# A change to a kernel

A Trainium2 kernel in raw Bass. Each change is traced through the code before it is run; then its result is given, and at the end why.

## The inputs

From the reference program:

~~~python
kernel_name = 'mk_vit_tower_d1_tok_img256_r4_bc3f97'
~~~

The reference program's inputs, by name, type and shape:

~~~text
x: float32 [16, 3, 224, 224]
L0_tok_ln1_g: float32 [192]
L0_tok_ln1_b: float32 [192]
L0_tok_W1: float32 [192, 64]
L0_tok_b1: float32 [64]
L0_tok_ln2_g: float32 [64]
L0_tok_ln2_b: float32 [64]
L0_tok_Wp1: float32 [64, 64]
L0_tok_bp1: float32 [64]
L0_tok_lnp_g: float32 [64]
L0_tok_lnp_b: float32 [64]
L0_tok_Wp2: float32 [64, 64]
L0_tok_bp2: float32 [64]
L0_attn_f_in_w: float32 [128, 64]
L0_attn_f_conv_w: float32 [64, 2]
L0_attn_f_conv_b: float32 [64]
L0_attn_f_xproj_w: float32 [48, 64]
L0_attn_f_dt_w: float32 [64, 16]
L0_attn_f_dt_b: float32 [64]
L0_attn_f_A_log: float32 [64, 16]
L0_attn_f_D: float32 [64]
L0_attn_f_out_w: float32 [64, 64]
L0_attn_r_in_w: float32 [128, 64]
L0_attn_r_conv_w: float32 [64, 2]
L0_attn_r_conv_b: float32 [64]
L0_attn_r_xproj_w: float32 [48, 64]
L0_attn_r_dt_w: float32 [64, 16]
L0_attn_r_dt_b: float32 [64]
L0_attn_r_A_log: float32 [64, 16]
L0_attn_r_D: float32 [64]
L0_attn_r_out_w: float32 [64, 64]
L0_ffn_router_w: float32 [8, 64]
L0_ffn_w1: float32 [8, 64, 64]
L0_ffn_b1: float32 [8, 64]
L0_ffn_w2: float32 [8, 64, 64]
L0_ffn_b2: float32 [8, 64]
~~~

## The kernel

This version passes the check below. Parts that the changes do not touch are left out, as marked.

~~~python
import numpy as np
import concourse.bass as bass
from concourse import mybir
from contextlib import ExitStack
F32 = mybir.dt.float32
BF16 = mybir.dt.bfloat16
ALU = mybir.AluOpType
ACT = mybir.ActivationFunctionType
AX_X = mybir.AxisListType.X
B, CH, IMG, PATCH = 16, 3, 224, 8
D = 64
NT = (IMG // PATCH) ** 2
COPIES = 3
L = COPIES * NT
NF = CH * PATCH * PATCH
NS = 16
NR = 16
NE = 8
EPS = 1e-5
PAIRS = B // 2
KF = NF // 2
HT = NT // 2
TC = NT + 1
TP = TC + 1
TH = TP // 2
DB = 8
NJ = D // DB
TILES = 2 * NJ
QJ = 4
NQ = TILES // QJ
CK = 294
NCK = L // CK
TT = 98
NTT = CK // TT
PACK = [
# ... lines 36 to 47 left out
AT, NW = {}, 0
# ... lines 49 to 51 left out
def vit_tower(nc, x, wpack, out):
    with ExitStack() as top:
        def sem(name):
            return top.enter_context(nc.semaphore(name))
        ps = top.enter_context(nc.psum_tensor("ps", [128, 8, 512], F32))
        wsb = top.enter_context(nc.sbuf_tensor("wsb", [128, NW], F32))
        h_d = nc.dram_tensor("h_d", (PAIRS + 1, 128, NT), F32, kind="Internal").ap()
        hn_d = nc.dram_tensor("hn_d", (PAIRS + 1, 128, TP), F32, kind="Internal").ap()
        h2_d = nc.dram_tensor("h2_d", (PAIRS + 2, 128, L), F32, kind="Internal").ap()
        def w(name):
            at, rows, cols = AT[name]
            return wsb[0:rows, at:at + cols]
        def w3(name, n):
            return w(name).rearrange("p (a b) -> p a b", a=n)
        w1c = top.enter_context(nc.sbuf_tensor("w1c", [KF, 2, D], F32))
        wp1g = top.enter_context(nc.sbuf_tensor("wp1g", [128, 128], F32))
        wp2c = top.enter_context(nc.sbuf_tensor("wp2c", [128, 128], F32))
        vecs = top.enter_context(nc.sbuf_tensor("vecs", [128, 8], F32))
        c0c, bp1c, bp2c = vecs[:, 0:1], vecs[:, 1:2], vecs[:, 2:3]
        v_c0, v_bp1, v_eps = vecs[:, 3:4], vecs[:, 4:5], vecs[:, 5:6]
        wconv = top.enter_context(nc.sbuf_tensor("wconv", [128, 2, D], F32))
        aneg = top.enter_context(nc.sbuf_tensor("aneg", [128, TILES], F32))
        selbc = top.enter_context(nc.sbuf_tensor("selbc", [96, QJ, 128], BF16))
        selcb = top.enter_context(nc.sbuf_tensor("selcb", [80, 8, 128], BF16))
# ... lines 76 to 79 left out
def tokenize(nc, ps, sem, w, w3, x, wpack, wsb, h_d, hn_d, h2_d, w1c, wp1g, wp2c, cols, wconv, aneg, selbc, selcb):
    c0c, bp1c, bp2c, v_c0, v_bp1, v_eps = cols
    with ExitStack() as ctx:
        def sb(name, shape, dt=F32):
            return ctx.enter_context(nc.sbuf_tensor(name, shape, dt))
# ... lines 85 to 90 left out
        unit = {n: [sb(f"{n}{h}", [128, HT]) for h in range(2)] for n in
                ("musq", "var1", "sd1", "rs1", "yc", "sq2", "sd2", "rs2", "tok", "sq3", "sd3", "rs3", "t3", "act",
                 "hs", "sq4", "sd4", "rs4")}
# ... lines 94 to 96 left out
        S = {n: [sem(f"t_{n}{h}") for h in range(2)] for n in
# ... lines 98 to 101 left out
        BY = {n: 16 if n in ("x_in", "h_out", "hn_out") else 1 for n in S}
        done = lambda i: i + 2
        last = lambda i: i + 1
        def images(h):
            return [(slice(64 * im, 64 * im + 64), slice(HT * im, HT * im + HT)) for im in range(2)]
        block = ctx.enter_context(nc.Block())
        @block.gpsimd
        def _(pool):
            for n in S:
                for h in range(2):
                    pool.sem_inc(S[n][h], BY[n])
        @block.sync
        def _(sp):
            sp.dma_start(wsb[:, :], wpack).then_inc(wload, 16)
            sp.wait_ge(zeroed, 1)
            sp.dma_start(h_d[0], zero[:, 0:NT]).then_inc(zstored, 16)
            sp.dma_start(hn_d[PAIRS], zero[:, 0:TP]).then_inc(zstored, 16)
            sp.dma_start(h2_d[PAIRS + 1], zero[:, :]).then_inc(zstored, 16)
            with sp.Fori(0, PAIRS) as i:
                for h in range(2):
                    sp.wait_ge(S["a_mm"][h], last(i))
                    sp.wait_ge(S["xsq"][h], last(i))
                    sp.wait_ge(S["sums"][h], last(i))
                    sp.dma_start(xin[h][:, :, :], x[i, h]).then_inc(S["x_in"][h], 16)
                for h in range(2):
                    sp.wait_ge(S["hs"][h], done(i))
                    sp.dma_start(h_d[i + 1, :, HT * h:HT * h + HT], unit["hs"][h][:, :]).then_inc(S["h_out"][h], 16)
                sp.wait_ge(S["ends"][0], done(i))
                sp.dma_start(hn_d[i], hns[:, :]).then_inc(S["hn_out"][0], 16)
            sp.wait_ge(zstored, 48)
            for h in range(2):
                sp.wait_ge(S["h_out"][h], 16 * done(PAIRS - 1))
            sp.wait_ge(S["hn_out"][0], 16 * done(PAIRS - 1))
# ... lines 135 to 198 left out
        def _(act):
            act.wait_ge(wload, 16)
            nc.scalar.activation(aneg[:, :], w("alog"), ACT.Exp).then_inc(su_act, 1)
            act.wait_ge(w_ready, 1)
            def square(i, h, name, src, bias=0.0):
                act.wait_ge(S[src[0]][h], done(i))
                nc.scalar.activation(unit[name][h][:, :], src[1], ACT.Square, bias=bias).then_inc(S[name][h], 1)
            def root(i, h, name, produced, src):
                act.wait_ge(S[produced][h], done(i))
                nc.scalar.activation(unit[name][h][:, :], src, ACT.Sqrt, bias=v_eps).then_inc(S[name][h], 1)
            with act.Fori(0, PAIRS) as i:
                for h in range(2):
                    act.wait_ge(S["x_in"][h], 16 * done(i))
                    act.wait_ge(S["sums"][h], last(i))
                    nc.scalar.activation(xsq[h][:, :, :], xin[h][:, :, :], ACT.Square).then_inc(S["xsq"][h], 1)
                for h in range(2):
                    square(i, h, "musq", ("stat_mm", bank(h, 1)))
                for h in range(2):
                    root(i, h, "sd1", "var1", unit["var1"][h][:, :])
                for h in range(2):
                    square(i, h, "sq2", ("yc", unit["yc"][h][:, :]), c0c)
                for h in range(2):
                    root(i, h, "sd2", "var2_mm", bank(h, 1))
                for h in range(2):
                    square(i, h, "sq3", ("u_mm", bank(h, 0)), bp1c)
                for h in range(2):
                    root(i, h, "sd3", "var3_mm", bank(h, 1))
                for h in range(2):
                    act.wait_ge(S["t3"][h], done(i))
                    nc.scalar.activation(unit["act"][h][:, :], unit["t3"][h][:, :], ACT.Silu, bias=w("bep"),
                                         scale=w("gp")).then_inc(S["act"][h], 1)
                for h in range(2):
                    square(i, h, "sq4", ("h_mm", bank(h, 0)), bp2c)
                    act.wait_ge(S["h_out"][h], 16 * last(i))
                    nc.scalar.activation(unit["hs"][h][:, :], bank(h, 2), ACT.Identity, bias=w("bp2"))\
                        .then_inc(S["hs"][h], 1)
                for h in range(2):
                    root(i, h, "sd4", "var4_mm", bank(h, 1))
# ... lines 237 to 252 left out
            nc.vector.tensor_copy(selcb[:, :, :].rearrange("p a b -> p (a b)"), w("selcb"))
# ... lines 254 to 307 left out
def mamba(nc, ps, sem, w, w3, h_d, hn_d, h2_d, wconv, aneg, selbc):
    with ExitStack() as ctx:
        def sb(name, shape, dt=F32):
            return ctx.enter_context(nc.sbuf_tensor(name, shape, dt))
# ... lines 312 to 326 left out
        osb = [sb(f"osb{k}", [128, HT]) for k in range(2)]
# ... lines 328 to 333 left out
        T = {n: sem("m_" + n) for n in per_tile}
        S = {n: sem("m_" + n) for n in per_image if n != "stk"}
        stk = [sem(f"m_stk{q}") for q in range(NQ)]
        q_used = [sem(f"m_q_used{q}") for q in range(NQ)]
        hfb_in, stored, ready = sem("hfb_in"), [sem(f"h2_stored{k}") for k in range(2)], sem("m_ready")
        READY = 2
        def tile(n, t):
            return n * TILES + (t + 3)
        def img(name, n, c):
            k = per_image[name]
            return n * k + (k + c)
        BX, BU, BY, BG = 0, 2, 4, 6
        def halves(bank):
            return ps[:, bank:bank + 2, 0:TH]
        def two(ap):
            return ap.rearrange("p (a b) -> p a b", a=2)
        def hi(ap):
            return ap.bitcast(BF16)[..., 1::2]
# ... lines 352 to 433 left out
            def finish(n, k, step):
                g = gate[k]
                if step == 0:
                    pool.wait_ge(S["yd_done"], img("yd_done", n, 1))
                    pool.wait_ge(S["out_mm"], img("out_mm", n, 0))
                    nc.gpsimd.tensor_tensor(fin[:, 0:TC], yall[:, 0, 0:TC], g[:, 0:TC], ALU.mult)\
                        .then_inc(S["e0_done"], 1)
                else:
                    at = TC + NT * (step - 1)
                    nc.gpsimd.tensor_tensor(yall[:, step, 1:TC], yall[:, step, 1:TC], g[:, 1:TC], ALU.mult)\
                        .then_inc(S["wg_done"], 1)
                    pool.wait_ge(S["e0_done"], img("e0_done", n, 1))
                    pool.wait_ge(S["wg_done"], img("wg_done", n, step))
                    nc.gpsimd.tensor_tensor(fin[:, at:at + NT], yall[:, step, 1:TC], fin[:, 1:TC], ALU.add)\
                        .then_inc(S["f_done"], 1)
# ... lines 449 to 483 left out
            def ahead_s(n, t):
                pe.wait_ge(T["da_done"], tile(n, t))
                bc(BX, t // QJ, t % QJ, 1, "s_bc")
            def rows_of(d, f, size):
                return hf[:, f:f + size] if d == 0 else hb[:, NT - f::-1][:, 0:size]
# ... lines 489 to 772 left out
def experts(nc, ps, sem, w, w3, h2_d, out, selcb, v_eps):
    UNITS = PAIRS * NCK
    G = NTT * 2
    with ExitStack() as ctx:
        def sb(name, shape, dt=F32):
            return ctx.enter_context(nc.sbuf_tensor(name, shape, dt))
        hx, xn, res, osb = ([sb(f"{n}{k}", [128, CK]) for k in range(2)] for n in ("hx", "xn", "res", "oute"))
        cparts = [sb(f"cparts{k}", [80, CK]) for k in range(2)]
        sq, sd, rs = sb("sqe", [128, CK]), sb("sde", [128, CK]), sb("rse", [128, CK])
        small = {n: sb("r_" + n, [TT, G, NE]) for n in
                 ("shift", "e", "p", "eq1", "key1", "sel1", "rest", "eq2", "key2", "sel2", "both", "comb")}
        one = {n: sb("r1_" + n, [TT, G]) for n in ("mx", "sum", "rsum", "m1", "k1", "m2", "k2", "den", "rden")}
        hid, scaled = ([sb(f"{n}{k}", [128, CK]) for k in range(2)] for n in ("hid", "hsc"))
        per_unit = dict(c_mm=1, sq=1, v_mm=1, sd=1, rs=1, xn=1, res=1, lg_mm=1, shift=1, e=1, route=21,
                        tr_mm=1, cb_hi=1, cb_mid=1, cb_lo=1, b_mm=8, h_mm=8, hid=8, scaled=8, l2_mm=8, o_done=1)
        S = {n: sem("e_" + n) for n in per_unit}
        hx_in = [sem(f"hx_in{k}") for k in range(2)]
        o_out = [sem(f"o_out{k}") for k in range(2)]
        ready = sem("e_ready")
        def unit(name, n, c):
            k = per_unit[name]
            return n * k + (2 * k + c)
        BC_, BV, BL, BB, BH, BO = 0, 1, 2, 3, 5, 7
        def hi(ap):
            return ap.bitcast(BF16)[..., 1::2]
        def wide(ap):
            return ap.unsqueeze(2).to_broadcast([TT, G, NE])
        block = ctx.enter_context(nc.Block())
        @block.sync
        def _(sp):
            def load(p, c, m, k):
                sp.wait_ge(S["res"], unit("res", m - 1, 0))
                sp.wait_ge(S["c_mm"], unit("c_mm", m - 1, 0))
                sp.dma_start(hx[k][:, :], h2_d[p + 1, :, bass.ds(c * CK, CK)] if type(c) is not int
                             else h2_d[p + 1, :, CK * c:CK * c + CK]).then_inc(hx_in[k], 16)
            sp.wait_ge(ready, 1)
            load(0, 0, 0, 0)
            load(0, 1, 1, 1)
            with sp.Fori(0, PAIRS) as p:
                for c in range(NCK):
                    n = p * NCK + c
                    if c + 2 < NCK:
                        load(p, c + 2, n + 2, c % 2)
                    else:
                        load(p + 1, c + 2 - NCK, n + 2, c % 2)
                    sp.wait_ge(S["o_done"], unit("o_done", n, 1))
                    sp.dma_start(out[p, :, CK * c:CK * c + CK], osb[c % 2][:, :]).then_inc(o_out[c % 2], 16)
            for k in range(2):
                sp.wait_ge(hx_in[k], 16 * (UNITS // 2 + 1))
                sp.wait_ge(o_out[k], 16 * (UNITS // 2 + 1))
        @block.gpsimd
        def _(pool):
            for n, k in per_unit.items():
                pool.sem_inc(S[n], 2 * k)
            for k in range(2):
                pool.sem_inc(o_out[k], 16)
            for k in range(2):
                nc.gpsimd.memset(cparts[k][:, :], 0.0)
            nc.gpsimd.drain().then_inc(ready, 1)
            def residual(m, k, loads):
                pool.wait_ge(hx_in[k], 16 * loads)
                pool.wait_ge(S["xn"], unit("xn", m, 1))
                pool.wait_ge(S["o_done"], unit("o_done", m - 1, 0))
                nc.gpsimd.tensor_tensor(res[k][:, :], hx[k][:, :], xn[k][:, :], ALU.add).then_inc(S["res"], 1)
            residual(0, 0, 1)
            with pool.Fori(0, UNITS // 2) as i:
                for k in range(2):
                    residual(i * 2 + (k + 1), 1 - k, i + 1 + k)
        @block.tensor
        def _(pe):
            def centre(m, k, loads):
                pe.wait_ge(hx_in[k], 16 * loads)
                pe.wait_ge(S["xn"], unit("xn", m, 0))
                nc.tensor.matmul(ps[:, BC_, 0:CK], w("cen"), hx[k][:, :], start=True, stop=True).then_inc(S["c_mm"], 1)
            def variance(m):
                pe.wait_ge(S["cb_lo"], unit("cb_lo", m, 0))
                pe.wait_ge(S["sq"], unit("sq", m, 1))
                nc.tensor.matmul(ps[:, BV, 0:CK], w("avg"), sq[:, :], start=True, stop=True).then_inc(S["v_mm"], 1)
            def logits(m, k):
                pe.wait_ge(S["xn"], unit("xn", m, 1))
                pe.wait_ge(S["shift"], unit("shift", m, 0))
                for t in range(NTT):
                    mm = nc.tensor.matmul(ps[0:TT, BL, 2 * NE * t:2 * NE * t + 2 * NE], xn[k][:, TT * t:TT * t + TT],
                                          w("router"), start=True, stop=True)
                mm.then_inc(S["lg_mm"], 1)
            def turn(m):
                pe.wait_ge(S["route"], unit("route", m, 21))
                pe.wait_ge(S["sd"], unit("sd", m, 1))
                for t in range(NTT):
                    mm = nc.tensor.transpose(ps[0:2 * NE, BV, TT * t:TT * t + TT],
                                             small["comb"][:, 2 * t:2 * t + 2, :].rearrange("p a b -> p (a b)"),
                                             w("ident"))
                mm.then_inc(S["tr_mm"], 1)
            def first(n, k, e):
                im, q = e // 4, e % 4
                rows = slice(64 * im, 64 * im + 64)
                if e == 0:
                    pe.wait_ge(S["cb_lo"], unit("cb_lo", n, 1))
                pe.wait_ge(S["scaled"], unit("scaled", n, e - 1))
                nc.tensor.matmul(ps[:, BB + e % 2, 0:CK], selcb[:, e, :], hi(cparts[k][:, :]),
                                 start=True, stop=True).then_inc(S["b_mm"], 1)
                pe.wait_ge(S["hid"], unit("hid", n, e - 1))
                nc.tensor.matmul(ps[:, BH + e % 2, 0:CK], w3("ew1", 4)[rows, q, :], xn[k][rows, :],
                                 start=True, stop=True).then_inc(S["h_mm"], 1)
            def second(n, k, e):
                im, q = e // 4, e % 4
                o = ps[64 * im:64 * im + 64, BO, 0:CK]
                if q == 0:
                    if im == 0:
                        pe.wait_ge(S["o_done"], unit("o_done", n, 0))
                    nc.tensor.matmul(o, w3("eb2", 2)[:, im, :], cparts[k][0:2 * NE, :], start=True, stop=False)
                pe.wait_ge(S["scaled"], unit("scaled", n, e + 1))
                nc.tensor.matmul(o, w3("ew2", 4)[:, q, :], scaled[e % 2][:, :], start=False, stop=(q == 3))\
                    .then_inc(S["l2_mm"], 1)
# ... lines 887 to 890 left out
            turn(0)
            with pe.Fori(0, UNITS // 2) as i:
                for k in range(2):
                    n = i * 2 + k
                    for e in range(8):
                        first(n, k, e)
                        if e == 0:
                            centre(n + 1, 1 - k, i + 1 + k)
                        if e == 1:
                            variance(n + 1)
                        if e == 3:
                            logits(n + 1, 1 - k)
                        if e == 7:
                            turn(n + 1)
                        if e > 0:
                            second(n, k, e - 1)
                    second(n, k, 7)
        @block.scalar
        def _(act):
            def square(m):
                act.wait_ge(S["c_mm"], unit("c_mm", m, 1))
                act.wait_ge(S["v_mm"], unit("v_mm", m, 0))
                nc.scalar.activation(sq[:, :], ps[:, BC_, 0:CK], ACT.Square).then_inc(S["sq"], 1)
            def root(m):
                act.wait_ge(S["v_mm"], unit("v_mm", m, 1))
                act.wait_ge(S["rs"], unit("rs", m, 0))
                nc.scalar.activation(sd[:, :], ps[:, BV, 0:CK], ACT.Sqrt, bias=v_eps).then_inc(S["sd"], 1)
            def exponent(m):
                act.wait_ge(S["shift"], unit("shift", m, 1))
                act.wait_ge(S["route"], unit("route", m, 0))
                nc.scalar.activation(small["e"][:, :, :], small["shift"][:, :, :], ACT.Exp).then_inc(S["e"], 1)
            def gelu(n, e):
                act.wait_ge(S["h_mm"], unit("h_mm", n, e + 1))
                act.wait_ge(S["scaled"], unit("scaled", n, e - 1))
                nc.scalar.activation(hid[e % 2][:, :], ps[:, BH + e % 2, 0:CK], ACT.Gelu, bias=w("eb1")[:, e % 4:e % 4 + 1])\
                    .then_inc(S["hid"], 1)
            square(0)
            root(0)
            exponent(0)
            with act.Fori(0, UNITS // 2) as i:
                for k in range(2):
                    n = i * 2 + k
                    for e in range(8):
                        gelu(n, e)
                        if e == 0:
                            square(n + 1)
                        if e == 1:
                            root(n + 1)
                        if e == 4:
                            exponent(n + 1)
        @block.vector
        def _(dve):
            def normalize(m, k):
                dve.wait_ge(S["sd"], unit("sd", m, 1))
                nc.vector.reciprocal(rs[:, :], sd[:, :]).then_inc(S["rs"], 1)
                dve.wait_ge(S["rs"], unit("rs", m, 1))
                dve.wait_ge(S["h_mm"], unit("h_mm", m - 1, 0))
                dve.wait_ge(S["res"], unit("res", m - 1, 0))
                nc.vector.tensor_tensor(xn[k][:, :], ps[:, BC_, 0:CK], rs[:, :], ALU.mult).then_inc(S["xn"], 1)
            def shift(m):
                lg = ps[0:TT, BL, 0:G * NE].rearrange("p (g e) -> p g e", e=NE)
                dve.wait_ge(S["lg_mm"], unit("lg_mm", m, 1))
                nc.vector.tensor_reduce(one["mx"][:, :], lg, AX_X, ALU.max).then_inc(S["route"], 1)
                dve.wait_ge(S["route"], unit("route", m, 1))
                nc.vector.tensor_tensor(small["shift"][:, :, :], lg, wide(one["mx"][:, :]), ALU.subtract)\
                    .then_inc(S["shift"], 1)
            def route(m):
                s = {n: a[:, :, :] for n, a in small.items()}
                o = {n: a[:, :] for n, a in one.items()}
                rank = w("rank").rearrange("p (g e) -> p g e", e=NE)
                tt, v = nc.vector.tensor_tensor, nc.vector
                dve.wait_ge(S["e"], unit("e", m, 1))
                v.tensor_reduce(o["sum"], s["e"], AX_X, ALU.add).then_inc(S["route"], 1)
                dve.wait_ge(S["route"], unit("route", m, 2))
                v.reciprocal(o["rsum"], o["sum"]).then_inc(S["route"], 1)
                dve.wait_ge(S["route"], unit("route", m, 3))
                tt(s["p"], s["e"], wide(o["rsum"]), ALU.mult).then_inc(S["route"], 1)
                dve.wait_ge(S["route"], unit("route", m, 4))
                v.tensor_reduce(o["m1"], s["p"], AX_X, ALU.max).then_inc(S["route"], 1)
                dve.wait_ge(S["route"], unit("route", m, 5))
                tt(s["eq1"], s["p"], wide(o["m1"]), ALU.is_ge).then_inc(S["route"], 1)
                dve.wait_ge(S["route"], unit("route", m, 6))
                tt(s["key1"], s["eq1"], rank, ALU.mult).then_inc(S["route"], 1)
                dve.wait_ge(S["route"], unit("route", m, 7))
                v.tensor_reduce(o["k1"], s["key1"], AX_X, ALU.max).then_inc(S["route"], 1)
                dve.wait_ge(S["route"], unit("route", m, 8))
                tt(s["sel1"], rank, wide(o["k1"]), ALU.is_equal).then_inc(S["route"], 1)
                dve.wait_ge(S["route"], unit("route", m, 9))
                v.scalar_tensor_tensor(out=s["rest"], in0=s["sel1"], scalar=-2.0, in1=s["p"], op0=ALU.mult,
                                       op1=ALU.add).then_inc(S["route"], 1)
                dve.wait_ge(S["route"], unit("route", m, 10))
                v.tensor_reduce(o["m2"], s["rest"], AX_X, ALU.max).then_inc(S["route"], 1)
                dve.wait_ge(S["route"], unit("route", m, 11))
                tt(s["eq2"], s["rest"], wide(o["m2"]), ALU.is_ge).then_inc(S["route"], 1)
                tt(o["den"], o["m1"], o["m2"], ALU.add).then_inc(S["route"], 1)
                dve.wait_ge(S["route"], unit("route", m, 13))
                tt(s["key2"], s["eq2"], rank, ALU.mult).then_inc(S["route"], 1)
                v.tensor_scalar(o["den"], o["den"], 1e-12, None, ALU.max).then_inc(S["route"], 1)
                dve.wait_ge(S["route"], unit("route", m, 15))
                v.tensor_reduce(o["k2"], s["key2"], AX_X, ALU.max).then_inc(S["route"], 1)
                v.reciprocal(o["rden"], o["den"]).then_inc(S["route"], 1)
                dve.wait_ge(S["route"], unit("route", m, 17))
                tt(s["sel2"], rank, wide(o["k2"]), ALU.is_equal).then_inc(S["route"], 1)
                dve.wait_ge(S["route"], unit("route", m, 18))
                tt(s["both"], s["sel1"], s["sel2"], ALU.add).then_inc(S["route"], 1)
                dve.wait_ge(S["route"], unit("route", m, 19))
                tt(s["both"], s["both"], s["p"], ALU.mult).then_inc(S["route"], 1)
                dve.wait_ge(S["route"], unit("route", m, 20))
                dve.wait_ge(S["tr_mm"], unit("tr_mm", m, 0))
                tt(s["comb"], s["both"], wide(o["rden"]), ALU.mult).then_inc(S["route"], 1)
            def spread(m, k):
                tr = ps[0:2 * NE, BV, 0:CK]
                c = cparts[k]
                dve.wait_ge(S["tr_mm"], unit("tr_mm", m, 1))
                dve.wait_ge(S["l2_mm"], unit("l2_mm", m - 1, 0))
                nc.vector.tensor_copy(c[0:16, :], tr).then_inc(S["cb_hi"], 1)
                dve.wait_ge(S["cb_hi"], unit("cb_hi", m, 1))
                nc.vector.tensor_tensor(c[32:48, :], tr, hi(c[0:16, :]), ALU.subtract).then_inc(S["cb_mid"], 1)
                dve.wait_ge(S["cb_mid"], unit("cb_mid", m, 1))
                nc.vector.tensor_tensor(c[64:80, :], c[32:48, :], hi(c[32:48, :]), ALU.subtract).then_inc(S["cb_lo"], 1)
            def scale(n, e):
                dve.wait_ge(S["b_mm"], unit("b_mm", n, e + 1))
                dve.wait_ge(S["hid"], unit("hid", n, e + 1))
                dve.wait_ge(S["l2_mm"], unit("l2_mm", n, e - 1))
                nc.vector.tensor_tensor(scaled[e % 2][:, :], ps[:, BB + e % 2, 0:CK], hid[e % 2][:, :], ALU.mult)\
                    .then_inc(S["scaled"], 1)
            def finish(n, k, stores):
                dve.wait_ge(S["l2_mm"], unit("l2_mm", n, 8))
                dve.wait_ge(S["res"], unit("res", n, 1))
                dve.wait_ge(o_out[k], 16 * stores)
                nc.vector.tensor_tensor(osb[k][:, :], ps[:, BO, 0:CK], res[k][:, :], ALU.add).then_inc(S["o_done"], 1)
# ... lines 1022 to 1024 left out
            route(0)
            spread(0, 0)
            with dve.Fori(0, UNITS // 2) as i:
                for k in range(2):
                    n = i * 2 + k
                    for e in range(8):
                        scale(n, e)
                        if e == 1:
                            normalize(n + 1, 1 - k)
                        if e == 3:
                            shift(n + 1)
                        if e == 4:
                            route(n + 1)
                    finish(n, k, i + 1)
                    spread(n + 1, 1 - k)
def pack_weights(a):
    p = np.zeros((128, NW), np.float32)
    def put(name, v):
        at, rows, cols = AT[name]
        p[0:rows, at:at + cols] = np.asarray(v).reshape(rows, cols)
# ... lines 1045 to 1100 left out
    eb2 = np.zeros((2, NE, 2, D), np.float32)
    selcb = np.zeros((80, 2, 4, 128), np.float32)
    for im in range(2):
# ... lines 1104 to 1113 left out
def kernel(**inputs):
# ... lines 1115 to 1124 left out
    args = [nc.dram_tensor(n, v.shape, _mybir.dt.from_np(v.dtype), kind="ExternalInput").ap()
            for n, v in arrays.items()]
    out = nc.dram_tensor("out_dram", (PAIRS, 128, L), F32, kind="ExternalOutput").ap()
# ... lines 1128 to 1132 left out
~~~

## The check

Each version is built for the chip and then run in the instruction-level simulator with its race detector on. The run must end, and the outputs must be finite and agree with the reference within bounds. A version can fail by a data race, a semaphore race, a deadlock, NaN or inf, wrong values, a read of memory that it has not written, or a refusal by the build. The simulator fills memory that was never written with NaN and refuses most reads of bytes that still belong to an earlier tile.

## Change 1, to the kernel above

~~~diff
--- before.py
+++ after.py
@@ -773,26 +773,30 @@
 def experts(nc, ps, sem, w, w3, h2_d, out, selcb, v_eps):
     UNITS = PAIRS * NCK
     G = NTT * 2
+    NB = 4
+    NQE = NE // 2
     with ExitStack() as ctx:
         def sb(name, shape, dt=F32):
             return ctx.enter_context(nc.sbuf_tensor(name, shape, dt))
-        hx, xn, res, osb = ([sb(f"{n}{k}", [128, CK]) for k in range(2)] for n in ("hx", "xn", "res", "oute"))
+        hx, xn, res = ([sb(f"{n}{k}", [128, CK]) for k in range(NB)] for n in ("hx", "xn", "res"))
+        osb = [sb(f"oute{k}", [128, CK]) for k in range(2)]
         cparts = [sb(f"cparts{k}", [80, CK]) for k in range(2)]
-        sq, sd, rs = sb("sqe", [128, CK]), sb("sde", [128, CK]), sb("rse", [128, CK])
+        sq, lnv, rs = sb("sqe", [128, CK]), sb("lnve", [128, CK]), sb("rse", [128, CK])
         small = {n: sb("r_" + n, [TT, G, NE]) for n in
                  ("shift", "e", "p", "eq1", "key1", "sel1", "rest", "eq2", "key2", "sel2", "both", "comb")}
         one = {n: sb("r1_" + n, [TT, G]) for n in ("mx", "sum", "rsum", "m1", "k1", "m2", "k2", "den", "rden")}
-        hid, scaled = ([sb(f"{n}{k}", [128, CK]) for k in range(2)] for n in ("hid", "hsc"))
-        per_unit = dict(c_mm=1, sq=1, v_mm=1, sd=1, rs=1, xn=1, res=1, lg_mm=1, shift=1, e=1, route=21,
-                        tr_mm=1, cb_hi=1, cb_mid=1, cb_lo=1, b_mm=8, h_mm=8, hid=8, scaled=8, l2_mm=8, o_done=1)
+        hid, scaled = ([sb(f"{n}{k}", [128, CK]) for k in range(4)] for n in ("hid", "hsc"))
+        ROUTE = 20
+        per_unit = dict(c_mm=1, sq=1, v_mm=1, ln=1, rs=1, xn=1, res=1, lg_mm=1, mx=1, shift=1, e=1, route=ROUTE,
+                        tr_mm=1, cb_hi=1, cb_mid=1, cb_lo=1, b_mm=8, h_mm=8, hid=8, scaled=8, l2_mm=NQE, o_done=1)
         S = {n: sem("e_" + n) for n in per_unit}
-        hx_in = [sem(f"hx_in{k}") for k in range(2)]
+        hx_in = [sem(f"hx_in{k}") for k in range(NB)]
         o_out = [sem(f"o_out{k}") for k in range(2)]
         ready = sem("e_ready")
         def unit(name, n, c):
             k = per_unit[name]
-            return n * k + (2 * k + c)
-        BC_, BV, BL, BB, BH, BO = 0, 1, 2, 3, 5, 7
+            return n * k + (NB * k + c)
+        BC_, BV, BO, BB, BH = 0, 1, 2, 3, 5
         def hi(ap):
             return ap.bitcast(BF16)[..., 1::2]
         def wide(ap):
@@ -800,44 +804,51 @@
         block = ctx.enter_context(nc.Block())
         @block.sync
         def _(sp):
-            def load(p, c, m, k):
-                sp.wait_ge(S["res"], unit("res", m - 1, 0))
-                sp.wait_ge(S["c_mm"], unit("c_mm", m - 1, 0))
-                sp.dma_start(hx[k][:, :], h2_d[p + 1, :, bass.ds(c * CK, CK)] if type(c) is not int
-                             else h2_d[p + 1, :, CK * c:CK * c + CK]).then_inc(hx_in[k], 16)
-            sp.wait_ge(ready, 1)
-            load(0, 0, 0, 0)
-            load(0, 1, 1, 1)
+            def load(p, c, k):
+                sp.dma_start(hx[k][:, :], h2_d[p + 1, :, CK * c:CK * c + CK]).then_inc(hx_in[k], 16)
+            for c in range(NB):
+                load(0, c, c)
             with sp.Fori(0, PAIRS) as p:
                 for c in range(NCK):
                     n = p * NCK + c
-                    if c + 2 < NCK:
-                        load(p, c + 2, n + 2, c % 2)
+                    sp.wait_ge(S["res"], unit("res", n, 1))
+                    if c + NB < NCK:
+                        load(p, c + NB, c % NB)
                     else:
-                        load(p + 1, c + 2 - NCK, n + 2, c % 2)
+                        load(p + 1, c + NB - NCK, c % NB)
                     sp.wait_ge(S["o_done"], unit("o_done", n, 1))
                     sp.dma_start(out[p, :, CK * c:CK * c + CK], osb[c % 2][:, :]).then_inc(o_out[c % 2], 16)
+            for k in range(NB):
+                sp.wait_ge(hx_in[k], 16 * (UNITS // NB + 1))
             for k in range(2):
-                sp.wait_ge(hx_in[k], 16 * (UNITS // 2 + 1))
                 sp.wait_ge(o_out[k], 16 * (UNITS // 2 + 1))
         @block.gpsimd
         def _(pool):
             for n, k in per_unit.items():
-                pool.sem_inc(S[n], 2 * k)
+                pool.sem_inc(S[n], NB * k)
             for k in range(2):
                 pool.sem_inc(o_out[k], 16)
-            for k in range(2):
                 nc.gpsimd.memset(cparts[k][:, :], 0.0)
             nc.gpsimd.drain().then_inc(ready, 1)
             def residual(m, k, loads):
                 pool.wait_ge(hx_in[k], 16 * loads)
+                pool.wait_ge(S["o_done"], unit("o_done", m - NB, 1))
+                pool.wait_ge(S["cb_lo"], unit("cb_lo", m - 2, 1))
                 pool.wait_ge(S["xn"], unit("xn", m, 1))
-                pool.wait_ge(S["o_done"], unit("o_done", m - 1, 0))
                 nc.gpsimd.tensor_tensor(res[k][:, :], hx[k][:, :], xn[k][:, :], ALU.add).then_inc(S["res"], 1)
+            def spread(m, k):
+                c = cparts[k]
+                pool.wait_ge(S["res"], unit("res", m + 1, 1))
+                pool.wait_ge(S["cb_mid"], unit("cb_mid", m, 1))
+                nc.gpsimd.tensor_tensor(c[64:80, :], c[32:48, :], hi(c[32:48, :]), ALU.subtract).then_inc(S["cb_lo"], 1)
             residual(0, 0, 1)
-            with pool.Fori(0, UNITS // 2) as i:
-                for k in range(2):
-                    residual(i * 2 + (k + 1), 1 - k, i + 1 + k)
+            residual(1, 1, 1)
+            spread(0, 0)
+            with pool.Fori(0, UNITS // NB) as i:
+                for k in range(NB):
+                    n = i * NB + k
+                    residual(n + 2, (k + 2) % NB, i + (k + 2) // NB + 1)
+                    spread(n + 1, (k + 1) % 2)
         @block.tensor
         def _(pe):
             def centre(m, k, loads):
@@ -845,198 +856,218 @@
                 pe.wait_ge(S["xn"], unit("xn", m, 0))
                 nc.tensor.matmul(ps[:, BC_, 0:CK], w("cen"), hx[k][:, :], start=True, stop=True).then_inc(S["c_mm"], 1)
             def variance(m):
-                pe.wait_ge(S["cb_lo"], unit("cb_lo", m, 0))
+                pe.wait_ge(S["shift"], unit("shift", m, 0))
                 pe.wait_ge(S["sq"], unit("sq", m, 1))
                 nc.tensor.matmul(ps[:, BV, 0:CK], w("avg"), sq[:, :], start=True, stop=True).then_inc(S["v_mm"], 1)
             def logits(m, k):
                 pe.wait_ge(S["xn"], unit("xn", m, 1))
-                pe.wait_ge(S["shift"], unit("shift", m, 0))
                 for t in range(NTT):
-                    mm = nc.tensor.matmul(ps[0:TT, BL, 2 * NE * t:2 * NE * t + 2 * NE], xn[k][:, TT * t:TT * t + TT],
+                    mm = nc.tensor.matmul(ps[0:TT, BV, 2 * NE * t:2 * NE * t + 2 * NE], xn[k][:, TT * t:TT * t + TT],
                                           w("router"), start=True, stop=True)
                 mm.then_inc(S["lg_mm"], 1)
             def turn(m):
-                pe.wait_ge(S["route"], unit("route", m, 21))
-                pe.wait_ge(S["sd"], unit("sd", m, 1))
+                pe.wait_ge(S["scaled"], unit("scaled", m - 1, NE - 1))
+                pe.wait_ge(S["route"], unit("route", m, ROUTE))
                 for t in range(NTT):
-                    mm = nc.tensor.transpose(ps[0:2 * NE, BV, TT * t:TT * t + TT],
+                    mm = nc.tensor.transpose(ps[0:2 * NE, BB, TT * t:TT * t + TT],
                                              small["comb"][:, 2 * t:2 * t + 2, :].rearrange("p a b -> p (a b)"),
                                              w("ident"))
                 mm.then_inc(S["tr_mm"], 1)
-            def first(n, k, e):
-                im, q = e // 4, e % 4
-                rows = slice(64 * im, 64 * im + 64)
-                if e == 0:
+            def first(n, k, q):
+                for im in range(2):
+                    rows, at = slice(64 * im, 64 * im + 64), 2 * q + im
+                    pe.wait_ge(S["hid"], unit("hid", n, at - 2 if at > 2 else min(at - 1, 0)))
+                    nc.tensor.matmul(ps[:, BH + at % 3, 0:CK], w3("ew1", 4)[rows, q, :], xn[k][rows, :],
+                                     start=True, stop=True).then_inc(S["h_mm"], 1)
+            def weights(n, k, q):
+                if q == 0:
                     pe.wait_ge(S["cb_lo"], unit("cb_lo", n, 1))
-                pe.wait_ge(S["scaled"], unit("scaled", n, e - 1))
-                nc.tensor.matmul(ps[:, BB + e % 2, 0:CK], selcb[:, e, :], hi(cparts[k][:, :]),
-                                 start=True, stop=True).then_inc(S["b_mm"], 1)
-                pe.wait_ge(S["hid"], unit("hid", n, e - 1))
-                nc.tensor.matmul(ps[:, BH + e % 2, 0:CK], w3("ew1", 4)[rows, q, :], xn[k][rows, :],
-                                 start=True, stop=True).then_inc(S["h_mm"], 1)
-            def second(n, k, e):
-                im, q = e // 4, e % 4
-                o = ps[64 * im:64 * im + 64, BO, 0:CK]
+                for im in range(2):
+                    pe.wait_ge(S["scaled"], unit("scaled", n, 2 * q + im - 1))
+                    nc.tensor.matmul(ps[:, BB + im, 0:CK], selcb[:, NQE * im + q, :], hi(cparts[k % 2][:, :]),
+                                     start=True, stop=True).then_inc(S["b_mm"], 1)
+            def second(n, k, q):
                 if q == 0:
-                    if im == 0:
-                        pe.wait_ge(S["o_done"], unit("o_done", n, 0))
-                    nc.tensor.matmul(o, w3("eb2", 2)[:, im, :], cparts[k][0:2 * NE, :], start=True, stop=False)
-                pe.wait_ge(S["scaled"], unit("scaled", n, e + 1))
-                nc.tensor.matmul(o, w3("ew2", 4)[:, q, :], scaled[e % 2][:, :], start=False, stop=(q == 3))\
-                    .then_inc(S["l2_mm"], 1)
+                    pe.wait_ge(S["o_done"], unit("o_done", n, 0))
+                    nc.tensor.matmul(ps[:, BO, 0:CK], w("eb2"), cparts[k % 2][0:2 * NE, :], start=True, stop=False)
+                for im in range(2):
+                    pe.wait_ge(S["scaled"], unit("scaled", n, 2 * q + im + 1))
+                for im in range(2):
+                    mm = nc.tensor.matmul(ps[64 * im:64 * im + 64, BO, 0:CK], w3("ew2", 4)[:, q, :],
+                                          scaled[(2 * q + im) % 4][:, :], start=False, stop=(q == NQE - 1))
+                mm.then_inc(S["l2_mm"], 1)
             pe.wait_ge(ready, 1)
             centre(0, 0, 1)
             variance(0)
             logits(0, 0)
+            centre(1, 1, 1)
+            variance(1)
+            logits(1, 1)
             turn(0)
-            with pe.Fori(0, UNITS // 2) as i:
-                for k in range(2):
-                    n = i * 2 + k
-                    for e in range(8):
-                        first(n, k, e)
-                        if e == 0:
-                            centre(n + 1, 1 - k, i + 1 + k)
-                        if e == 1:
-                            variance(n + 1)
-                        if e == 3:
-                            logits(n + 1, 1 - k)
-                        if e == 7:
-                            turn(n + 1)
-                        if e > 0:
-                            second(n, k, e - 1)
-                    second(n, k, 7)
+            centre(2, 2, 1)
+            variance(2)
+            with pe.Fori(0, UNITS // NB) as i:
+                for k in range(NB):
+                    n = i * NB + k
+                    for q in range(NQE):
+                        first(n, k, q)
+                        weights(n, k, q)
+                        if q == 0:
+                            centre(n + 3, (k + 3) % NB, i + (k + 3) // NB + 1)
+                        if q == 1:
+                            logits(n + 2, (k + 2) % NB)
+                        if q == 3:
+                            variance(n + 3)
+                        if q > 0:
+                            second(n, k, q - 1)
+                    turn(n + 1)
+                    second(n, k, NQE - 1)
         @block.scalar
         def _(act):
             def square(m):
+                act.wait_ge(S["v_mm"], unit("v_mm", m, 0))
                 act.wait_ge(S["c_mm"], unit("c_mm", m, 1))
-                act.wait_ge(S["v_mm"], unit("v_mm", m, 0))
                 nc.scalar.activation(sq[:, :], ps[:, BC_, 0:CK], ACT.Square).then_inc(S["sq"], 1)
-            def root(m):
+            def norm(m):
                 act.wait_ge(S["v_mm"], unit("v_mm", m, 1))
-                act.wait_ge(S["rs"], unit("rs", m, 0))
-                nc.scalar.activation(sd[:, :], ps[:, BV, 0:CK], ACT.Sqrt, bias=v_eps).then_inc(S["sd"], 1)
+                nc.scalar.activation(lnv[:, :], ps[:, BV, 0:CK], ACT.Ln, bias=v_eps).then_inc(S["ln"], 1)
+                act.wait_ge(S["xn"], unit("xn", m, 0))
+                act.wait_ge(S["ln"], unit("ln", m, 1))
+                nc.scalar.activation(rs[:, :], lnv[:, :], ACT.Exp, scale=-0.5).then_inc(S["rs"], 1)
             def exponent(m):
+                act.wait_ge(S["route"], unit("route", m, 0))
                 act.wait_ge(S["shift"], unit("shift", m, 1))
-                act.wait_ge(S["route"], unit("route", m, 0))
                 nc.scalar.activation(small["e"][:, :, :], small["shift"][:, :, :], ACT.Exp).then_inc(S["e"], 1)
-            def gelu(n, e):
-                act.wait_ge(S["h_mm"], unit("h_mm", n, e + 1))
-                act.wait_ge(S["scaled"], unit("scaled", n, e - 1))
-                nc.scalar.activation(hid[e % 2][:, :], ps[:, BH + e % 2, 0:CK], ACT.Gelu, bias=w("eb1")[:, e % 4:e % 4 + 1])\
-                    .then_inc(S["hid"], 1)
+            def gelu(n, s):
+                act.wait_ge(S["scaled"], unit("scaled", n, s - 3))
+                act.wait_ge(S["h_mm"], unit("h_mm", n, s + 1))
+                nc.scalar.activation(hid[s % 4][:, :], ps[:, BH + s % 3, 0:CK], ACT.Gelu,
+                                     bias=w("eb1")[:, s // 2:s // 2 + 1]).then_inc(S["hid"], 1)
+            act.wait_ge(ready, 1)
+            nc.scalar.preload_act_table_set("natural_log_exp_and_others")
             square(0)
-            root(0)
+            norm(0)
+            square(1)
+            norm(1)
             exponent(0)
-            with act.Fori(0, UNITS // 2) as i:
-                for k in range(2):
-                    n = i * 2 + k
-                    for e in range(8):
-                        gelu(n, e)
-                        if e == 0:
-                            square(n + 1)
-                        if e == 1:
-                            root(n + 1)
-                        if e == 4:
-                            exponent(n + 1)
+            square(2)
+            with act.Fori(0, UNITS // NB) as i:
+                for k in range(NB):
+                    n = i * NB + k
+                    nc.scalar.preload_act_table_set("natural_log_exp_and_others")
+                    norm(n + 2)
+                    exponent(n + 1)
+                    for s in range(NE):
+                        gelu(n, s)
+                        if s == 3:
+                            square(n + 3)
         @block.vector
         def _(dve):
+            s = {n: a[:, :, :] for n, a in small.items()}
+            o = {n: a[:, :] for n, a in one.items()}
+            rank = w("rank").rearrange("p (g e) -> p g e", e=NE)
+            tt, v = nc.vector.tensor_tensor, nc.vector
             def normalize(m, k):
-                dve.wait_ge(S["sd"], unit("sd", m, 1))
-                nc.vector.reciprocal(rs[:, :], sd[:, :]).then_inc(S["rs"], 1)
+                dve.wait_ge(S["h_mm"], unit("h_mm", m - NB, 8))
+                dve.wait_ge(S["res"], unit("res", m - NB, 1))
                 dve.wait_ge(S["rs"], unit("rs", m, 1))
-                dve.wait_ge(S["h_mm"], unit("h_mm", m - 1, 0))
-                dve.wait_ge(S["res"], unit("res", m - 1, 0))
                 nc.vector.tensor_tensor(xn[k][:, :], ps[:, BC_, 0:CK], rs[:, :], ALU.mult).then_inc(S["xn"], 1)
             def shift(m):
-                lg = ps[0:TT, BL, 0:G * NE].rearrange("p (g e) -> p g e", e=NE)
+                lg = ps[0:TT, BV, 0:G * NE].rearrange("p (g e) -> p g e", e=NE)
                 dve.wait_ge(S["lg_mm"], unit("lg_mm", m, 1))
-                nc.vector.tensor_reduce(one["mx"][:, :], lg, AX_X, ALU.max).then_inc(S["route"], 1)
-                dve.wait_ge(S["route"], unit("route", m, 1))
-                nc.vector.tensor_tensor(small["shift"][:, :, :], lg, wide(one["mx"][:, :]), ALU.subtract)\
-                    .then_inc(S["shift"], 1)
-            def route(m):
-                s = {n: a[:, :, :] for n, a in small.items()}
-                o = {n: a[:, :] for n, a in one.items()}
-                rank = w("rank").rearrange("p (g e) -> p g e", e=NE)
-                tt, v = nc.vector.tensor_tensor, nc.vector
-                dve.wait_ge(S["e"], unit("e", m, 1))
-                v.tensor_reduce(o["sum"], s["e"], AX_X, ALU.add).then_inc(S["route"], 1)
-                dve.wait_ge(S["route"], unit("route", m, 2))
-                v.reciprocal(o["rsum"], o["sum"]).then_inc(S["route"], 1)
-                dve.wait_ge(S["route"], unit("route", m, 3))
-                tt(s["p"], s["e"], wide(o["rsum"]), ALU.mult).then_inc(S["route"], 1)
-                dve.wait_ge(S["route"], unit("route", m, 4))
-                v.tensor_reduce(o["m1"], s["p"], AX_X, ALU.max).then_inc(S["route"], 1)
-                dve.wait_ge(S["route"], unit("route", m, 5))
-                tt(s["eq1"], s["p"], wide(o["m1"]), ALU.is_ge).then_inc(S["route"], 1)
-                dve.wait_ge(S["route"], unit("route", m, 6))
-                tt(s["key1"], s["eq1"], rank, ALU.mult).then_inc(S["route"], 1)
-                dve.wait_ge(S["route"], unit("route", m, 7))
-                v.tensor_reduce(o["k1"], s["key1"], AX_X, ALU.max).then_inc(S["route"], 1)
-                dve.wait_ge(S["route"], unit("route", m, 8))
-                tt(s["sel1"], rank, wide(o["k1"]), ALU.is_equal).then_inc(S["route"], 1)
-                dve.wait_ge(S["route"], unit("route", m, 9))
-                v.scalar_tensor_tensor(out=s["rest"], in0=s["sel1"], scalar=-2.0, in1=s["p"], op0=ALU.mult,
-                                       op1=ALU.add).then_inc(S["route"], 1)
-                dve.wait_ge(S["route"], unit("route", m, 10))
-                v.tensor_reduce(o["m2"], s["rest"], AX_X, ALU.max).then_inc(S["route"], 1)
-                dve.wait_ge(S["route"], unit("route", m, 11))
-                tt(s["eq2"], s["rest"], wide(o["m2"]), ALU.is_ge).then_inc(S["route"], 1)
-                tt(o["den"], o["m1"], o["m2"], ALU.add).then_inc(S["route"], 1)
-                dve.wait_ge(S["route"], unit("route", m, 13))
-                tt(s["key2"], s["eq2"], rank, ALU.mult).then_inc(S["route"], 1)
-                v.tensor_scalar(o["den"], o["den"], 1e-12, None, ALU.max).then_inc(S["route"], 1)
-                dve.wait_ge(S["route"], unit("route", m, 15))
-                v.tensor_reduce(o["k2"], s["key2"], AX_X, ALU.max).then_inc(S["route"], 1)
-                v.reciprocal(o["rden"], o["den"]).then_inc(S["route"], 1)
-                dve.wait_ge(S["route"], unit("route", m, 17))
-                tt(s["sel2"], rank, wide(o["k2"]), ALU.is_equal).then_inc(S["route"], 1)
-                dve.wait_ge(S["route"], unit("route", m, 18))
-                tt(s["both"], s["sel1"], s["sel2"], ALU.add).then_inc(S["route"], 1)
-                dve.wait_ge(S["route"], unit("route", m, 19))
-                tt(s["both"], s["both"], s["p"], ALU.mult).then_inc(S["route"], 1)
-                dve.wait_ge(S["route"], unit("route", m, 20))
-                dve.wait_ge(S["tr_mm"], unit("tr_mm", m, 0))
-                tt(s["comb"], s["both"], wide(o["rden"]), ALU.mult).then_inc(S["route"], 1)
+                v.tensor_reduce(o["mx"], lg, AX_X, ALU.max).then_inc(S["mx"], 1)
+                dve.wait_ge(S["e"], unit("e", m, 0))
+                dve.wait_ge(S["mx"], unit("mx", m, 1))
+                tt(s["shift"], lg, wide(o["mx"]), ALU.subtract).then_inc(S["shift"], 1)
+            def route(m, part):
+                def after(c):
+                    dve.wait_ge(S["route"], unit("route", m, c))
+                if part == 0:
+                    dve.wait_ge(S["e"], unit("e", m, 1))
+                    v.tensor_reduce(o["sum"], s["e"], AX_X, ALU.add).then_inc(S["route"], 1)
+                    after(1)
+                    v.reciprocal(o["rsum"], o["sum"]).then_inc(S["route"], 1)
+                    after(2)
+                    tt(s["p"], s["e"], wide(o["rsum"]), ALU.mult).then_inc(S["route"], 1)
+                if part == 1:
+                    after(3)
+                    v.tensor_reduce(o["m1"], s["p"], AX_X, ALU.max).then_inc(S["route"], 1)
+                    after(4)
+                    tt(s["eq1"], s["p"], wide(o["m1"]), ALU.is_ge).then_inc(S["route"], 1)
+                    after(5)
+                    tt(s["key1"], s["eq1"], rank, ALU.mult).then_inc(S["route"], 1)
+                if part == 2:
+                    after(6)
+                    v.tensor_reduce(o["k1"], s["key1"], AX_X, ALU.max).then_inc(S["route"], 1)
+                    after(7)
+                    tt(s["sel1"], rank, wide(o["k1"]), ALU.is_equal).then_inc(S["route"], 1)
+                    after(8)
+                    v.scalar_tensor_tensor(out=s["rest"], in0=s["sel1"], scalar=-2.0, in1=s["p"], op0=ALU.mult,
+                                           op1=ALU.add).then_inc(S["route"], 1)
+                if part == 3:
+                    after(9)
+                    v.tensor_reduce(o["m2"], s["rest"], AX_X, ALU.max).then_inc(S["route"], 1)
+                    after(10)
+                    tt(s["eq2"], s["rest"], wide(o["m2"]), ALU.is_ge).then_inc(S["route"], 1)
+                    tt(o["den"], o["m1"], o["m2"], ALU.add).then_inc(S["route"], 1)
+                if part == 4:
+                    after(12)
+                    tt(s["key2"], s["eq2"], rank, ALU.mult).then_inc(S["route"], 1)
+                    v.tensor_scalar(o["den"], o["den"], 1e-12, None, ALU.max).then_inc(S["route"], 1)
+                    after(14)
+                    v.tensor_reduce(o["k2"], s["key2"], AX_X, ALU.max).then_inc(S["route"], 1)
+                    v.reciprocal(o["rden"], o["den"]).then_inc(S["route"], 1)
+                if part == 5:
+                    after(16)
+                    tt(s["sel2"], rank, wide(o["k2"]), ALU.is_equal).then_inc(S["route"], 1)
+                    after(17)
+                    tt(s["both"], s["sel1"], s["sel2"], ALU.add).then_inc(S["route"], 1)
+                if part == 6:
+                    after(18)
+                    tt(s["both"], s["both"], s["p"], ALU.mult).then_inc(S["route"], 1)
+                    after(19)
+                    dve.wait_ge(S["tr_mm"], unit("tr_mm", m, 0))
+                    tt(s["comb"], s["both"], wide(o["rden"]), ALU.mult).then_inc(S["route"], 1)
             def spread(m, k):
-                tr = ps[0:2 * NE, BV, 0:CK]
-                c = cparts[k]
+                dve.wait_ge(S["l2_mm"], unit("l2_mm", m - 2, NQE))
                 dve.wait_ge(S["tr_mm"], unit("tr_mm", m, 1))
-                dve.wait_ge(S["l2_mm"], unit("l2_mm", m - 1, 0))
+                c, tr = cparts[k], ps[0:2 * NE, BB, 0:CK]
                 nc.vector.tensor_copy(c[0:16, :], tr).then_inc(S["cb_hi"], 1)
                 dve.wait_ge(S["cb_hi"], unit("cb_hi", m, 1))
                 nc.vector.tensor_tensor(c[32:48, :], tr, hi(c[0:16, :]), ALU.subtract).then_inc(S["cb_mid"], 1)
-                dve.wait_ge(S["cb_mid"], unit("cb_mid", m, 1))
-                nc.vector.tensor_tensor(c[64:80, :], c[32:48, :], hi(c[32:48, :]), ALU.subtract).then_inc(S["cb_lo"], 1)
-            def scale(n, e):
-                dve.wait_ge(S["b_mm"], unit("b_mm", n, e + 1))
-                dve.wait_ge(S["hid"], unit("hid", n, e + 1))
-                dve.wait_ge(S["l2_mm"], unit("l2_mm", n, e - 1))
-                nc.vector.tensor_tensor(scaled[e % 2][:, :], ps[:, BB + e % 2, 0:CK], hid[e % 2][:, :], ALU.mult)\
+            def finish(n, k, stores):
+                dve.wait_ge(o_out[k % 2], 16 * stores)
+                dve.wait_ge(S["res"], unit("res", n, 1))
+                dve.wait_ge(S["l2_mm"], unit("l2_mm", n, NQE))
+                nc.vector.tensor_tensor(osb[k % 2][:, :], ps[:, BO, 0:CK], res[k][:, :], ALU.add)\
+                    .then_inc(S["o_done"], 1)
+            def scale(n, at):
+                dve.wait_ge(S["l2_mm"], unit("l2_mm", n, at // 2 - 1))
+                dve.wait_ge(S["b_mm"], unit("b_mm", n, at + 1))
+                dve.wait_ge(S["hid"], unit("hid", n, at + 1))
+                nc.vector.tensor_tensor(scaled[at % 4][:, :], ps[:, BB + at % 2, 0:CK], hid[at % 4][:, :], ALU.mult)\
                     .then_inc(S["scaled"], 1)
-            def finish(n, k, stores):
-                dve.wait_ge(S["l2_mm"], unit("l2_mm", n, 8))
-                dve.wait_ge(S["res"], unit("res", n, 1))
-                dve.wait_ge(o_out[k], 16 * stores)
-                nc.vector.tensor_tensor(osb[k][:, :], ps[:, BO, 0:CK], res[k][:, :], ALU.add).then_inc(S["o_done"], 1)
             dve.wait_ge(ready, 1)
             normalize(0, 0)
             shift(0)
-            route(0)
+            normalize(1, 1)
+            shift(1)
+            for part in range(7):
+                route(0, part)
             spread(0, 0)
-            with dve.Fori(0, UNITS // 2) as i:
-                for k in range(2):
-                    n = i * 2 + k
-                    for e in range(8):
-                        scale(n, e)
-                        if e == 1:
-                            normalize(n + 1, 1 - k)
-                        if e == 3:
-                            shift(n + 1)
-                        if e == 4:
-                            route(n + 1)
-                    finish(n, k, i + 1)
-                    spread(n + 1, 1 - k)
+            with dve.Fori(0, UNITS // NB) as i:
+                for k in range(NB):
+                    n = i * NB + k
+                    normalize(n + 2, (k + 2) % NB)
+                    route(n + 1, 0)
+                    for at in range(NE):
+                        scale(n, at)
+                        if at < 6:
+                            route(n + 1, at + 1)
+                        if at == 3:
+                            shift(n + 2)
+                    spread(n + 1, (k + 1) % 2)
+                    finish(n, k, i * 2 + (k // 2 + 1))
 def pack_weights(a):
     p = np.zeros((128, NW), np.float32)
     def put(name, v):
~~~

### Trace

**Step 1. The hunks, in order.**
- Names: `NB = 4` buffers for hx, xn and res; osb stays at 2; `sd` becomes `lnv`; hid and scaled go to 4; semaphores `ln` and `mx` are new, route has 20 counts, l2_mm has 4; `unit` offset is NB\*k. Banks: BC_ 0, BV 1, BO 2, BB 3-4, BH 5-7; BL is gone.
- sync: loads run 4 ahead and no longer wait on `ready`; hx_in has 4 semaphores.
- gpsimd: initial counts NB\*k; residual runs 2 ahead; Pool takes the third part of spread (c[64:80]).
- tensor: logits moves into BV, transposes into BB; first/weights/second go by q; eb2 becomes one 128-column matmul.
- scalar: Ln then Exp replace Sqrt and reciprocal; table preloads; hid % 4, banks % 3.
- vector: route in seven parts, normalize 2 ahead, spread before finish.

**Step 2. Sizes and load counts.** L = 2352, NCK = 8, UNITS = 64. Slot c%4 gets one prologue load and 16 loop loads, so `16 * (UNITS // NB + 1)` = 272 is exact. Load n+4 overwrites the slot of n after `S["res"]` unit(n,1). Did the centring matmul also finish reading it? res(n) waits xn(n), which waits rs, ln, v_mm, sq and c_mm in turn; yes. The final loads read h2_d[9], which tokenize fills with zeros. Residual n+2 asks for load number (n+2)//4+1: n=0,k=0 gives 1; n=2 gives 2; n=63 asks slot 1 for 17, which exists. Centre n+3 at n=63 is unit 66, slot 2, load 17; exists.

**Step 3. Can SP load before `ready`?** The prologue loads use only hx_in, which Pool never initialises, and read DRAM written in an earlier block. The first later wait is res >= 4+0+1 = 5, which needs Pool's 4 and one residual. The end of mamba's block is left out, but `ready` never ordered mamba's stores either: it came from this block's memsets. Nothing printed breaks here.

**Step 4. BH and hid.** Banks run 5,6,7,5,6,7,5,6 in a unit. at=3 waits hid count 1 (gelu 0, bank 5). at=0 waits 8n-1, so gelu 6 of the last unit, bank 5, is done; at=1 and at=2 wait for all eight, which covers bank 6 (gelu 7) and bank 7 (gelu 5). gelu(s) waits scaled s-3, so scale s-4 has released hid[s%4]. Closed.

**Step 5. BB and the transposes.** weights at = 2q+im waits scaled count at-1, so scale at-2 is finished with bank 3 or 4. turn(n+1) writes bank 3 after scaled(n,7), that is scale 6, the last reader of bank 3; scale 7 reads bank 4. The next b_mm into bank 3 waits cb_lo, which follows cb_mid and so both reads of `tr`. turn(0) asks -8+32+7 = 31 of an initial 32. No collision.

**Step 6. BV, shared by variance and logits.** logits(m) waits xn(m), which waits rs and ln, so ScalarE has read the variance. variance(m+1) waits shift count m+1, so both DVE reads of the logits are done: `shift` waits `mx` first. The issue order is logits(n+2) at q=1 and variance(n+3) at q=3, consistent. In the prologue variance(1) waits shift 0 and variance(2) waits shift 1. The removed shift wait in logits is covered by variance. Each start=True matmul there writes its own columns and none accumulates afterwards.

**Step 7. BC_, sq, lnv, rs.** centre(m) waits xn(m-1), after which ScalarE's square is also done. square waits v_mm(m-1) for sq. Does Ln overwrite lnv while the last Exp reads it? v_mm(m) follows shift(m-1), lg_mm(m-1), xn(m-1), rs(m-1): ordered. Exp waits xn(m-1) for rs and ln(m) for lnv. ScalarE and DVE reads of bank 0 are separated by the rs chain.

**Step 8. BO.** `w("eb2")` is 16 by 128, since its old view was w3(…,2)[:, im, :] with 64 columns each, so it writes rows 0-127 with start=True. The printed array `(2, NE, 2, D)` has the same layout. The halves then add at start=False to bits set on all quadrants and columns. Nothing else uses bank 2, so no start clears them (the Trainium skill's PSUM page makes the zero region the bank by written quadrants). The first matmul waits o_done(n,0), so finish(n-1) has read. The l2_mm increment sits on the second half; matmuls complete in program order per the Trainium skill's TensorE page, so it covers both.

**Step 9. scaled, cparts, xn, res, osb.** scale(at) waits l2_mm count at//2-1: at=4 waits 1, so second(0) released scaled[0]; at=0 waits -1, so second(2) of the previous unit is done, and slot 0 was last used by at=4. Correct. spread(m) waits all 4 l2 counts of m-2; those follow b_mm and cb_lo of m-2, so Pool's read of c[32:48] is over too. xn[k] waits h_mm(m-4,8) and res(m-4), while logits m-4 was already met by DVE's own shift. res[k] waits o_done(m-4). osb: n=0 and 1 ask 16, n=2 and 3 ask 32, n=63 asks 16\*32; initial 16 plus n//2 earlier stores match. The final 16\*33 matches.

**Step 10. Route counts.** sum 1, rsum 2, p 3, m1 4, eq1 5, key1 6, k1 7, sel1 8, rest 9, m2 10, eq2 11, den 12, key2 13, max 14, k2 15, rden 16, sel2 17, both 18, product 19, comb 20. Each `after` equals its producer. Part 3's den reads m1 and m2 after 10. e waits route(m,0), shift waits e(m,0), comb waits tr_mm(m,0). mx is overwritten only after lg_mm(m), which follows shift(m-1).

**Step 11. Does anything deadlock?** Prologue: PE logits(0) needs xn 0; centre(1), variance(1) need shift 0; DVE shift(1) needs exponent(0), which ACT issues after norm(1), itself needing only v_mm 1. turn(0) needs route(0). square(2) needs centre(2), issued after turn(0); DVE spread(0) needs only turn(0). In the loop, norm(n+2) uses v_mm(n+2) from the trip before; normalize(n+2) follows; centre(n+3) at q=0, logits(n+2) at q=1. Scale 3 needs b_mm and hid 4, both available by q=1, then shift(n+2) runs. square(n+3) comes after gelu 3. Variance at q=3 has all of these. turn(n+1) needs comb, issued after scale 5, and second(3) follows without holding any of them. Pool's residual(n+2) needs finish(n-2) and its own cb_lo(n). No cycle. The last trip, n=63, runs route 64, shift 65 and variance 66, with all counts present.

**Step 12. Operand rules.** Pool's subtraction reads SBUF partitions 32-47 and writes 64-79; there is no PSUM operand, and both inputs start in one quadrant. The Trainium skill says each core handles its native partitions and does not say whether an output at another start is refused; this stays open. Ln and Exp are together in `natural_log_exp_and_others`, as the skill's ScalarE page has it; the argument form accepted by the preload call is not visible. The gelu needs another set, and the build places loads before the activations that need one. Exp(-0.5·ln) is a few hundred ULP at most, far from visible unless a routing tie flips. For padding units ln(0+eps) is finite.

**Step 13. Space.** hx, xn, res add 6\*1176 and hid, scaled add 4\*1176 bytes: 11760 per partition. The total cannot be formed from the printed lines.

**Step 14. Weighing.** No fault was found. The riskiest new access is the transpose into bank 3, shared with the weights; `pe.wait_ge(S["scaled"], unit("scaled", m - 1, NE - 1))` and the cb_lo wait close it. What remains is the unseen builder handling of the preload and the Pool partition shift. A pass is the forecast.

Verdict before the run: it passes the check (chance of passing: 83 in 100).

### Result

The version passed the check.

## Why change 1 passed

A near version was refused by the build:

~~~text
ValueError: I-3640 (InstTensorTensor): ins[0], tensor 'ps', is in PSUM, which the Pool engine (nc.gpsimd) cannot read or write, and the compiler refuses it. Issue this instruction on nc.vector or nc.scalar, or give it a tensor in SBUF
  line 79, in vit_tower: experts(nc, ps, sem, w, w3, h2_d, out, selcb, v_eps)
  line 825, in experts: @block.gpsimd
  line 852, in _: spread(0, 0)
  line 841, in spread: nc.gpsimd.tensor_tensor(c[32:48, :], ps[0:2 * NE, BL, 0:CK], hi(c[0:16, :]), ALU.subtract)\
~~~

From that version to this one (the hunks that bear on the fault; 4 others are left out):

~~~diff
--- before.py
+++ after.py
@@ -834,18 +834,12 @@
                 pool.wait_ge(hx_in[k], 16 * loads)
                 pool.wait_ge(S["o_done"], unit("o_done", m - NB, 1))
+                pool.wait_ge(S["cb_lo"], unit("cb_lo", m - 2, 1))
                 pool.wait_ge(S["xn"], unit("xn", m, 1))
                 nc.gpsimd.tensor_tensor(res[k][:, :], hx[k][:, :], xn[k][:, :], ALU.add).then_inc(S["res"], 1)
             def spread(m, k):
                 c = cparts[k]
-                pool.wait_ge(S["cb_hi"], unit("cb_hi", m, 1))
-                nc.gpsimd.tensor_tensor(c[32:48, :], ps[0:2 * NE, BL, 0:CK], hi(c[0:16, :]), ALU.subtract)\
-                    .then_inc(S["cb_mid"], 1)
+                pool.wait_ge(S["res"], unit("res", m + 1, 1))
                 pool.wait_ge(S["cb_mid"], unit("cb_mid", m, 1))
                 nc.gpsimd.tensor_tensor(c[64:80, :], c[32:48, :], hi(c[32:48, :]), ALU.subtract).then_inc(S["cb_lo"], 1)
-            def finish(n, k, stores):
-                pool.wait_ge(o_out[k % 2], 16 * stores)
-                pool.wait_ge(S["l2_mm"], unit("l2_mm", n, NQE))
-                nc.gpsimd.tensor_tensor(osb[k % 2][:, :], ps[:, BO, 0:CK], res[k][:, :], ALU.add)\
-                    .then_inc(S["o_done"], 1)
             residual(0, 0, 1)
             residual(1, 1, 1)
@@ -856,5 +850,4 @@
                     residual(n + 2, (k + 2) % NB, i + (k + 2) // NB + 1)
                     spread(n + 1, (k + 1) % 2)
-                    finish(n, k, i * 2 + (k // 2 + 1))
         @block.tensor
         def _(pe):
@@ -1040,5 +1032,14 @@
                 dve.wait_ge(S["l2_mm"], unit("l2_mm", m - 2, NQE))
                 dve.wait_ge(S["tr_mm"], unit("tr_mm", m, 1))
-                nc.vector.tensor_copy(cparts[k][0:16, :], ps[0:2 * NE, BL, 0:CK]).then_inc(S["cb_hi"], 1)
+                c, tr = cparts[k], ps[0:2 * NE, BB, 0:CK]
+                nc.vector.tensor_copy(c[0:16, :], tr).then_inc(S["cb_hi"], 1)
+                dve.wait_ge(S["cb_hi"], unit("cb_hi", m, 1))
+                nc.vector.tensor_tensor(c[32:48, :], tr, hi(c[0:16, :]), ALU.subtract).then_inc(S["cb_mid"], 1)
+            def finish(n, k, stores):
+                dve.wait_ge(o_out[k % 2], 16 * stores)
+                dve.wait_ge(S["res"], unit("res", n, 1))
+                dve.wait_ge(S["l2_mm"], unit("l2_mm", n, NQE))
+                nc.vector.tensor_tensor(osb[k % 2][:, :], ps[:, BO, 0:CK], res[k][:, :], ALU.add)\
+                    .then_inc(S["o_done"], 1)
             def scale(n, at):
                 dve.wait_ge(S["l2_mm"], unit("l2_mm", n, at // 2 - 1))
@@ -1064,7 +1065,8 @@
                         if at < 6:
                             route(n + 1, at + 1)
-                        if at == 5:
+                        if at == 3:
                             shift(n + 2)
                     spread(n + 1, (k + 1) % 2)
+                    finish(n, k, i * 2 + (k // 2 + 1))
 def pack_weights(a):
     p = np.zeros((128, NW), np.float32)
~~~

The easiest break is moving part of the expert epilogue to Pool, which can read only SBUF operands. The code keeps every PSUM read on other engines. DVE performs `nc.vector.tensor_tensor(c[32:48, :], tr, hi(c[0:16, :]), ALU.subtract)` with `tr = ps[0:2 * NE, BB, 0:CK]`. Pool receives only `c[64:80, :]` computed from `c[32:48, :]`, both in `cparts`, after `pool.wait_ge(S["cb_mid"], unit("cb_mid", m, 1))`. The near version issued the middle subtraction as `nc.gpsimd.tensor_tensor(c[32:48, :], ps[0:2 * NE, BL, 0:CK], ...)`; the build refused `ins[0], tensor 'ps'` at `spread(0, 0)`. The message itself states the rule, and the Trainium skill's PSUM page says the same.

Its Pool `finish` read `ps[:, BO, 0:CK]` and breaks the same rule. That is not run, since the build stopped earlier. This version moves it to DVE, with a wait on `res`.

The bank reuse that came along also holds. Transposes enter bank 3 after seven scaled counts of the previous unit, so scale 6 has read it. Logits and variance alternate in bank 1 through `xn` and `shift`.

On a chip. No chip run of this version is shown, and a pass in the simulator leaves that open.

The trace in hindsight. The forecast was right. Step 12 decided the operand question: it states "there is no PSUM operand" for Pool's subtraction. Steps 5 and 6 closed the bank sharing, and step 11 the order. No step that the verdict rests on is false, but three clauses are loose. Step 10 says each `after` equals its producer, yet `sel2` reads `k2`, count 15, after `after(16)`, which is merely stricter. Step 11 says that `centre(1)` needs shift 0, but it waits for `xn` 0 and its load, and only `variance(1)` waits for shift 0. Step 11 also says that `norm(1)` needs only v_mm 1, but its Exp also waits for `xn` 0, which is met by then. Recounted and correct: 272 for `hx_in`, 31 of 32 for `turn(0)`, load 17 for units 65 and 66, 20 route counts, 11760 bytes.

The result settles three doubts for the build and simulator: the preload argument, Pool's output starting at another partition, and space. Step 3 rested partly on the left-out end of `mamba`, step 8 on the left-out size of `eb2`, and step 12's "a few hundred ULP at most" was a guess for the Ln part. Step 11 named the new `cb_lo` wait in `residual`, but the trace did not discuss Pool's `res` wait in `spread`.

To carry over. When work moves from the Vector engine to Pool, check each operand's memory: only steps whose inputs and output all lie in SBUF may move, so a split chain must keep its PSUM-reading links on Vector or Scalar.
